# A change to a kernel

A Trainium2 kernel in raw Bass for eight cores. Each change is traced through the code before it is run; then its result is given, and at the end why.

## The inputs

From the reference program:

~~~python
kernel_name = 'mk_dlrm_tower_d1_rec_r8_fe93c4'
~~~

The reference program's inputs, by name, type and shape, before any split over the cores:

~~~text
dense_ctx: float32 [2048, 16]
ids: int32 [2048, 27]
tbl_0: float32 [1000, 128]
tbl_1: float32 [1250, 128]
tbl_2: float32 [1000, 128]
tbl_3: float32 [1000, 128]
tbl_4: float32 [12500, 128]
tbl_5: float32 [1250, 128]
tbl_6: float32 [1000, 128]
tbl_7: float32 [1000, 128]
tbl_8: float32 [12500, 128]
tbl_9: float32 [125000, 128]
tbl_10: float32 [12500, 128]
tbl_11: float32 [1000, 128]
tbl_12: float32 [1000, 128]
tbl_13: float32 [12500, 128]
tbl_14: float32 [12500, 128]
tbl_15: float32 [12500, 128]
tbl_16: float32 [1250, 128]
tbl_17: float32 [12500, 128]
tbl_18: float32 [1000, 128]
tbl_19: float32 [12500, 128]
tbl_20: float32 [1000, 128]
tbl_21: float32 [1000, 128]
tbl_22: float32 [1000, 128]
tbl_23: float32 [1000, 128]
tbl_24: float32 [12500, 128]
tbl_25: float32 [1000, 128]
tbl_26: float32 [1000, 128]
W_top1: float32 [367, 512]
b_top1: float32 [512]
W_top2: float32 [512, 256]
b_top2: float32 [256]
W_top3: float32 [256, 1]
~~~

## The kernel

This version passes the check below.

~~~python
from contextlib import ExitStack
import numpy as np
import concourse.bass as bass
from concourse import mybir
F32 = mybir.dt.float32
F32R = mybir.dt.float32r
I32 = mybir.dt.int32
ALU = mybir.AluOpType
ACT = mybir.ActivationFunctionType
P = 128
CORES = 8
BATCH = 2048
B = BATCH // CORES
HALVES = B // P
F = 27
D = 128
CTX = 16
H1, H2 = 512, 256
PAIRS = F * (F - 1) // 2
ROWS = 1000
CHUNKS = -(-ROWS // P)
ONE_HOT = (2, 3, 11, 12, 20, 21, 22, 23, 25, 26)
UNIT = 2
HOT_UNITS = len(ONE_HOT) // UNIT
RAW_SLOTS = 4
SPLIT_SLOTS = 4
HOT_SLOTS = 3
ACT_CHUNKS = (0, 2, 2, 1, 2)
GATHERED = tuple(f for f in range(F) if f not in ONE_HOT)
SIZES = (4, 4, 4, 4, 1)
assert sum(SIZES) == len(GATHERED)
ROW_ORDER = [(h, k) for h in range(HALVES) for k in range(len(SIZES))]
ROW_UNITS = [GATHERED[sum(SIZES[:k]):sum(SIZES[:k + 1])] for k in range(len(SIZES))]
COLUMNS = ONE_HOT + GATHERED
FS = 32
J = 7
LAST_J = F - 3 * J
CTX_ROWS = slice(F, F + 4)
CTX_J = CTX // 4
STRIP = P // 4
GROUPS = 8
BANKS = 8
X_BANKS = (0, 1)
GRAM_BANKS = range(2, 6)
L1_BANKS = (6, 7, 6, 7)
L2_BANKS = ((0, 1), (2, 3))
Y_BANK = 4
assert GROUPS * len(GRAM_BANKS) == STRIP
ACT_SAMPLES = (0, 1)
DVE_SAMPLES = (2, 3)
T1 = H1 // P
T2 = H2 // P
W3_AT = T1 * H2
B1_AT = W3_AT + T2
B2_AT = B1_AT + T1
REST = B2_AT + T2
WHOLE_UNITS = 1
WHOLE = WHOLE_UNITS * UNIT
assert WHOLE <= RAW_SLOTS
FILLS = (("hot", 0), ("hot", 1), ("row", 0, 0), ("hot", 2), ("row", 0, 1), ("row", 0, 2), ("hot", 3),
         ("row", 0, 3), ("hot", 4), ("row", 0, 4), ("row", 1, 0), ("row", 1, 1), ("row", 1, 2), ("row", 1, 3),
         ("row", 1, 4))
def fills_of(h):
    return 1 + max(i for i, s in enumerate(FILLS) if s[0] == "hot" or s[1] <= h)
def build(nc, ids, hot_ids, ctx_t, tables, hot_tables, w1z, rest, out):
    ctx = ExitStack()
    with ctx:
        def sb(name, shape, dt=F32):
            return ctx.enter_context(nc.sbuf_tensor(name, shape, dt))
        def psum(name, shape):
            return ctx.enter_context(nc.psum_tensor(name, shape, F32))
        def sem(name):
            return ctx.enter_context(nc.semaphore(name))
        ident = sb("ident", [P, P])
        row_of = sb("row_of", [P, CHUNKS])
        minus_row = sb("minus_row", [P, CHUNKS])
        ids_sb = sb("ids_sb", [P, HALVES, F], I32)
        hot_ids_sb = sb("hot_ids_sb", [P, HOT_UNITS, UNIT * B], I32)
        raw = sb("raw", [P, RAW_SLOTS, CHUNKS * D])
        tab_hi = sb("tab_hi", [P, SPLIT_SLOTS, CHUNKS * D], F32R)
        tab_lo = sb("tab_lo", [P, SPLIT_SLOTS, CHUNKS * D], F32R)
        one_hot = sb("one_hot", [P, HOT_SLOTS, CHUNKS, UNIT * B], F32R)
        rows = sb("rows", [P, HALVES, len(GATHERED), D])
        x = sb("x", [P, B, FS])
        z = sb("z", [P, J, B])
        w1 = sb("w1", [P, J, H1])
        rest_sb = sb("rest_sb", [P, REST])
        h1 = sb("h1", [P, T1, B])
        h2 = sb("h2", [P, T2, B])
        y = sb("y", [1, B])
        banks = psum("banks", [P, BANKS, 512])
        y_ps = banks[0:1, Y_BANK, 0:B]
        def w2(k, c):
            return rest_sb[:, k * H2 + c * P:k * H2 + (c + 1) * P]
        def w3(c):
            return rest_sb[:, W3_AT + c:W3_AT + c + 1]
        def b1(t):
            return rest_sb[:, B1_AT + t:B1_AT + t + 1]
        def b2(c):
            return rest_sb[:, B2_AT + c:B2_AT + c + 1]
        ids_loaded = sem("ids_loaded")
        hot_ids_loaded = [sem(f"hot_ids_loaded{u}") for u in range(HOT_UNITS)]
        raw_loaded = [sem(f"raw_loaded{i}") for i in range(RAW_SLOTS)]
        w1_loaded = sem("w1_loaded")
        rest_loaded = sem("rest_loaded")
        ctx_loaded = sem("ctx_loaded")
        gathered = [[sem(f"gathered{h}_{k}") for k in range(len(SIZES))] for h in range(HALVES)]
        stored = sem("stored")
        ident_zero = sem("ident_zero")
        ident_done = sem("ident_done")
        row_done = sem("row_done")
        x_pads_done = sem("x_pads_done")
        z_pads_done = sem("z_pads_done")
        oh_ready = sem("oh_ready")
        oh_act_ready = sem("oh_act_ready")
        distance_done = sem("distance_done")
        minus_row_done = sem("minus_row_done")
        hot_done = sem("hot_done")
        tab_hi_done = sem("tab_hi_done")
        tab_lo_done = sem("tab_lo_done")
        transposed = sem("transposed")
        x_out = sem("x_out")
        gram_ready = sem("gram_ready")
        z_act = sem("z_act")
        z_dve = sem("z_dve")
        l1_ready = sem("l1_ready")
        relu1_act = sem("relu1_act")
        relu1_dve = sem("relu1_dve")
        l2_ready = sem("l2_ready")
        relu2_act = sem("relu2_act")
        relu2_dve = sem("relu2_dve")
        y_ready = sem("y_ready")
        y_done = sem("y_done")
        def half(h):
            return slice(h * P, (h + 1) * P)
        def copy_pairs(engine, copy, h, samples, signal):
            src = banks[:, GRAM_BANKS[0]:GRAM_BANKS[-1] + 1, 0:GROUPS * 2 * F].rearrange(
                "p a (g e m) -> p e m a g", e=2, m=F)
            dst = z[:, :, half(h)].rearrange("p j (s a g) -> p s j a g", s=4, g=GROUPS)
            engine.wait_ge(gram_ready, h + 1)
            for s in samples:
                for q in range(4):
                    nj = J if q < 3 else LAST_J
                    last = copy(dst[32 * q:32 * q + F, s, 0:nj], src[32 * s:32 * s + F, s % 2, q * J:q * J + nj])
            last.then_inc(signal, 1)
        block = ctx.enter_context(nc.Block())
        @block.sync
        def _(sp):
            def load_hot_ids(u):
                sp.dma_start(hot_ids_sb[:, u, :],
                             hot_ids[u:u + 1, :].to_broadcast([P, UNIT * B])).then_inc(hot_ids_loaded[u], 16)
            def load_table(i):
                before = i - RAW_SLOTS
                if 0 <= before < WHOLE:
                    sp.wait_ge(hot_done, before + 1)
                elif before >= 0:
                    sp.wait_ge(tab_lo_done, before - WHOLE + 1)
                sp.dma_start(raw[:, i % RAW_SLOTS, :], hot_tables[i, :, :]).then_inc(raw_loaded[i % RAW_SLOTS], 16)
            sp.dma_start(ids_sb[:, :, :], ids.rearrange("(h p) f -> p h f", p=P)).then_inc(ids_loaded, 16)
            load_hot_ids(0)
            for i in range(RAW_SLOTS):
                load_table(i)
                if i + 1 < HOT_UNITS:
                    load_hot_ids(i + 1)
            sp.wait_ge(z_pads_done, 1)
            sp.dma_start(z[CTX_ROWS, 0:CTX_J, :], ctx_t.rearrange("(r j) b -> r j b", j=CTX_J)).then_inc(ctx_loaded, 16)
            for i in range(RAW_SLOTS, len(ONE_HOT)):
                load_table(i)
            sp.dma_start(w1[:, :, :], w1z).then_inc(w1_loaded, 16)
            sp.dma_start(rest_sb[:, :], rest).then_inc(rest_loaded, 16)
            sp.wait_ge(y_done, 1)
            sp.dma_start(out.rearrange("b o -> o b"), y[:, :]).then_inc(stored, 16)
            sp.wait_ge(stored, 16)
        @block.gpsimd
        def _(pool):
            pool.memset(ident[:, :], 0.0).then_inc(ident_zero, 1)
            pool.wait_ge(ident_zero, 1)
            pool.affine_select(out=ident[:, :], in_=ident[:, :], compare_op=ALU.not_equal, fill=1.0,
                               base=0, pattern=[[-1, P]], channel_multiplier=1).then_inc(ident_done, 1)
            pool.iota(row_of[:, :], pattern=[[1, CHUNKS]], base=0, channel_multiplier=CHUNKS,
                      allow_small_or_imprecise_dtypes=True).then_inc(row_done, 1)
            pool.memset(x[:, :, F:FS], 0.0).then_inc(x_pads_done, 1)
            pool.wait_ge(ids_loaded, 16)
            for h, k in ROW_ORDER:
                for f in ROW_UNITS[k]:
                    pool.indirect_dma_start(
                        out=rows[:, h, GATHERED.index(f), :], out_offset=None, in_=tables[f][:, :],
                        in_offset=bass.IndirectOffsetOnAxis(ap=ids_sb[:, h, f:f + 1], axis=0),
                    ).then_inc(gathered[h][k], 16)
        @block.vector
        def _(dve):
            def compare(u, chunks):
                dve.wait_ge(hot_ids_loaded[u], 16)
                if u >= HOT_SLOTS:
                    dve.wait_ge(hot_done, UNIT * (u - HOT_SLOTS + 1))
                for c in chunks:
                    dve.tensor_scalar(one_hot[:, u % HOT_SLOTS, c, :], hot_ids_sb[:, u, :],
                                      row_of[:, c:c + 1], None, ALU.is_equal).then_inc(oh_ready, 1)
            def split_table(i):
                dve.wait_ge(tab_hi_done, i - WHOLE + 1)
                slot = (i - WHOLE) % SPLIT_SLOTS
                dve.tensor_tensor(tab_lo[:, slot, :], raw[:, i % RAW_SLOTS, :], tab_hi[:, slot, :].bitcast(F32),
                                  ALU.subtract).then_inc(tab_lo_done, 1)
            def copy_z(h):
                copy_pairs(dve, dve.tensor_copy, h, DVE_SAMPLES, z_dve)
            def relu1(h, t):
                if (h, t) == (0, 1):
                    dve.wait_ge(rest_loaded, 16)
                dve.wait_ge(l1_ready, T1 * h + t + 1)
                dve.tensor_scalar(h1[:, t, half(h)], banks[:, L1_BANKS[t], 0:P], b1(t), 0.0,
                                  ALU.add, ALU.max).then_inc(relu1_dve, 1)
            def relu2(h):
                dve.wait_ge(l2_ready, h + 1)
                dve.tensor_scalar(h2[:, 1, half(h)], banks[:, L2_BANKS[h][1], 0:P], b2(1), 0.0,
                                  ALU.add, ALU.max).then_inc(relu2_dve, 1)
            dve.memset(z[:, :, :], 1.0).then_inc(z_pads_done, 1)
            dve.wait_ge(row_done, 1)
            compare(0, range(8))
            compare(1, range(6))
            compare(2, range(6))
            split_table(2)
            split_table(3)
            compare(3, range(5))
            split_table(4)
            compare(3, range(5, 7))
            split_table(5)
            split_table(6)
            split_table(7)
            compare(4, range(6))
            split_table(8)
            split_table(9)
            dve.wait_ge(z_pads_done, 1)
            copy_z(0)
            copy_z(1)
            relu1(0, 1)
            relu1(0, 3)
            relu2(0)
            relu1(1, 1)
            relu1(1, 3)
            relu2(1)
            dve.wait_ge(y_ready, HALVES)
            dve.tensor_copy(y[:, :].rearrange("o (h i s) -> o h s i", h=HALVES, s=4),
                            y_ps.rearrange("o (h s i) -> o h s i", h=HALVES, s=4)).then_inc(y_done, 1)
        @block.scalar
        def _(act):
            act.wait_ge(row_done, 1)
            act.activation(minus_row[:, :], row_of[:, :], ACT.Copy, scale=-1.0).then_inc(minus_row_done, 1)
            def compare(u):
                act.wait_ge(minus_row_done, 1)
                act.wait_ge(hot_ids_loaded[u], 16)
                if u >= HOT_SLOTS:
                    act.wait_ge(hot_done, UNIT * (u - HOT_SLOTS + 1))
                chunks = range(CHUNKS - ACT_CHUNKS[u], CHUNKS)
                for c in chunks:
                    act.activation(one_hot[:, u % HOT_SLOTS, c, :], hot_ids_sb[:, u, :], ACT.Abs,
                                   bias=minus_row[:, c:c + 1]).then_inc(distance_done, 1)
                for n, c in enumerate(chunks):
                    act.wait_ge(distance_done, sum(ACT_CHUNKS[:u]) + n + 1)
                    at = one_hot[:, u % HOT_SLOTS, c, :]
                    act.activation(at, at.bitcast(F32), ACT.Relu, bias=1.0, scale=-1.0).then_inc(oh_act_ready, 1)
            def split_table(i):
                act.wait_ge(raw_loaded[i % RAW_SLOTS], 16 * (i // RAW_SLOTS + 1))
                if i - WHOLE >= SPLIT_SLOTS:
                    act.wait_ge(hot_done, i - SPLIT_SLOTS + 1)
                act.copy(tab_hi[:, (i - WHOLE) % SPLIT_SLOTS, :], raw[:, i % RAW_SLOTS, :]).then_inc(tab_hi_done, 1)
            def copy_x(unit, s0, ns, at):
                c = COLUMNS.index(unit[0])
                act.copy(x[:, s0:s0 + ns, c:c + len(unit)],
                         banks[:, X_BANKS[at % len(X_BANKS)], 0:len(unit) * ns].rearrange("p (f b) -> p b f", b=ns)
                         ).then_inc(x_out, 1)
            def copy_hot(u):
                act.wait_ge(hot_done, UNIT * (u + 1))
                copy_x(ONE_HOT[UNIT * u:UNIT * u + UNIT], 0, B, FILLS.index(("hot", u)))
            def copy_rows(h, k):
                act.wait_ge(transposed, ROW_ORDER.index((h, k)) + 1)
                copy_x(ROW_UNITS[k], h * P, P, FILLS.index(("row", h, k)))
            def copy_z(h):
                copy_pairs(act, act.copy, h, ACT_SAMPLES, z_act)
            def relu1(h, t):
                if (h, t) == (0, 0):
                    act.wait_ge(rest_loaded, 16)
                act.wait_ge(l1_ready, T1 * h + t + 1)
                act.activation(h1[:, t, half(h)], banks[:, L1_BANKS[t], 0:P], ACT.Relu,
                               bias=b1(t)).then_inc(relu1_act, 1)
            def relu2(h):
                act.wait_ge(l2_ready, h + 1)
                act.activation(h2[:, 0, half(h)], banks[:, L2_BANKS[h][0], 0:P], ACT.Relu,
                               bias=b2(0)).then_inc(relu2_act, 1)
            compare(1)
            compare(2)
            split_table(2)
            split_table(3)
            copy_hot(0)
            compare(3)
            split_table(4)
            split_table(5)
            copy_hot(1)
            split_table(6)
            copy_rows(0, 0)
            split_table(7)
            copy_hot(2)
            copy_rows(0, 1)
            split_table(8)
            copy_rows(0, 2)
            split_table(9)
            compare(4)
            copy_hot(3)
            copy_rows(0, 3)
            copy_hot(4)
            copy_rows(0, 4)
            copy_rows(1, 0)
            copy_rows(1, 1)
            act.wait_ge(z_pads_done, 1)
            copy_rows(1, 2)
            copy_rows(1, 3)
            copy_rows(1, 4)
            copy_z(0)
            copy_z(1)
            relu1(0, 0)
            relu1(0, 2)
            relu2(0)
            relu1(1, 0)
            relu1(1, 2)
            relu2(1)
        @block.tensor
        def _(pe):
            def bank_free(fill):
                at = FILLS.index(fill)
                if at >= len(X_BANKS):
                    pe.wait_ge(x_out, at - len(X_BANKS) + 1)
                return banks[:, X_BANKS[at % len(X_BANKS)], :]
            def hot_unit(u):
                dst = bank_free(("hot", u))
                whole = u < WHOLE_UNITS
                for i in range(UNIT):
                    table = UNIT * u + i
                    slot = (table - WHOLE) % SPLIT_SLOTS
                    if whole:
                        pe.wait_ge(raw_loaded[table], 16)
                        parts = [raw[:, table, :]]
                    else:
                        pe.wait_ge(tab_lo_done, table - WHOLE + 1)
                        parts = [tab_hi[:, slot, :], tab_lo[:, slot, :]]
                    for c in range(CHUNKS):
                        if i == 0:
                            own = CHUNKS - ACT_CHUNKS[u]
                            if c < own:
                                pe.wait_ge(oh_ready, CHUNKS * u - sum(ACT_CHUNKS[:u]) + c + 1)
                            else:
                                pe.wait_ge(oh_act_ready, sum(ACT_CHUNKS[:u]) + c - own + 1)
                        hot = one_hot[:, u % HOT_SLOTS, c, i * B:(i + 1) * B]
                        if whole:
                            hot = hot.bitcast(F32)
                        for n, part in enumerate(parts):
                            last = pe.matmul(dst[:, i * B:(i + 1) * B], part[:, c * D:(c + 1) * D], hot,
                                             start=(c == n == 0), stop=(c == CHUNKS - 1 and n == len(parts) - 1))
                    last.then_inc(hot_done, 1)
            def row_unit(h, k):
                dst = bank_free(("row", h, k))
                if (h, k) == (0, 0):
                    pe.wait_ge(ident_done, 1)
                pe.wait_ge(gathered[h][k], 16 * len(ROW_UNITS[k]))
                for i, f in enumerate(ROW_UNITS[k]):
                    last = pe.transpose(dst[:, i * P:(i + 1) * P], rows[:, h, GATHERED.index(f), :], ident[:, :])
                last.then_inc(transposed, 1)
            def gram(h):
                pe.wait_ge(x_out, fills_of(h))
                if h == 0:
                    pe.wait_ge(x_pads_done, 1)
                else:
                    pe.wait_ge(z_act, h)
                    pe.wait_ge(z_dve, h)
                for i in range(STRIP):
                    bank, at = GRAM_BANKS[i // GROUPS], i % GROUPS * 2 * F
                    for s in (0, 2):
                        s0 = h * P + 4 * i + s
                        last = pe.matmul(banks[32 * s:32 * s + 2 * FS, bank, at:at + 2 * F],
                                         x[:, s0:s0 + 2, :].rearrange("p b f -> p (b f)"), x[:, s0:s0 + 2, 0:F],
                                         start=True, stop=True)
                last.then_inc(gram_ready, 1)
            def wait_relu1(h, t):
                pe.wait_ge(relu1_dve if t % 2 else relu1_act, T1 // 2 * h + t // 2 + 1)
            def layer1(h, t):
                if (h, t) == (0, 0):
                    pe.wait_ge(w1_loaded, 16)
                    pe.wait_ge(ctx_loaded, 16)
                if t == 0:
                    pe.wait_ge(z_act, h + 1)
                    pe.wait_ge(z_dve, h + 1)
                if L1_BANKS[t] in L1_BANKS[:t]:
                    wait_relu1(h, t - 2)
                dst = banks[:, L1_BANKS[t], 0:P]
                for j in range(J):
                    last = pe.matmul(dst, w1[:, j, t * P:(t + 1) * P], z[:, j, half(h)],
                                     start=(j == 0), stop=(j == J - 1))
                last.then_inc(l1_ready, 1)
            def layer2(h, t):
                if (h, t) == (0, 0):
                    pe.wait_ge(rest_loaded, 16)
                wait_relu1(h, t)
                for c in range(T2):
                    last = pe.matmul(banks[:, L2_BANKS[h][c], 0:P], w2(t, c), h1[:, t, half(h)],
                                     start=(t == 0), stop=(t == T1 - 1))
                if t == T1 - 1:
                    last.then_inc(l2_ready, 1)
            def layer3(h):
                for c, done in enumerate((relu2_act, relu2_dve)):
                    pe.wait_ge(done, h + 1)
                    last = pe.matmul(y_ps[:, half(h)], w3(c), h2[:, c, half(h)], start=(c == 0), stop=(c == T2 - 1))
                last.then_inc(y_ready, 1)
            hot_unit(0)
            hot_unit(1)
            row_unit(0, 0)
            hot_unit(2)
            row_unit(0, 1)
            row_unit(0, 2)
            hot_unit(3)
            row_unit(0, 3)
            hot_unit(4)
            row_unit(0, 4)
            row_unit(1, 0)
            row_unit(1, 1)
            row_unit(1, 2)
            row_unit(1, 3)
            row_unit(1, 4)
            gram(0)
            gram(1)
            layer1(0, 0)
            layer1(0, 1)
            layer2(0, 0)
            layer1(0, 2)
            layer2(0, 1)
            layer1(0, 3)
            layer2(0, 2)
            layer2(0, 3)
            layer1(1, 0)
            layer1(1, 1)
            layer3(0)
            layer2(1, 0)
            layer1(1, 2)
            layer2(1, 1)
            layer1(1, 3)
            layer2(1, 2)
            layer2(1, 3)
            layer3(1)
def w1_rows():
    unused = PAIRS + CTX
    at = np.full((4, 32, J), unused)
    for q in range(4):
        for j in range(J):
            m = q * J + j
            for n in range(m + 1, F):
                a, b = sorted((COLUMNS[m], COLUMNS[n]))
                at[q, n, j] = a * F - a * (a + 1) // 2 + b - a - 1
    at[0, CTX_ROWS, 0:CTX_J] = PAIRS + np.arange(CTX).reshape(-1, CTX_J)
    assert sorted(at[at != unused]) == [*range(unused)]
    return at.reshape(P, J)
def by_strip(a):
    return a.reshape(len(a), -1, STRIP, 4).swapaxes(2, 3).reshape(len(a), -1)
def by_partition(a):
    return a.reshape(-1, P, a.shape[-1]).transpose(1, 0, 2).reshape(P, -1)
def kernel(**inputs):
    import concourse.bacc as bacc
    from concourse.bass_utils import run_bass_kernel_spmd as run
    nc = bacc.Bacc("TRN2", target_bir_lowering=False, num_devices=CORES)
    arrays = [{} for _ in range(CORES)]
    def given(name, of_core):
        for core in range(CORES):
            arrays[core]["in_" + name] = of_core[core]
        a = of_core[0]
        return nc.dram_tensor("in_" + name, a.shape, mybir.dt.from_np(a.dtype), kind="ExternalInput").ap()
    def repeated(name, a):
        return given(name, [np.ascontiguousarray(a)] * CORES)
    def split(name, a, axis, shape):
        return given(name, [np.ascontiguousarray(part).reshape(shape) for part in np.split(a, CORES, axis)])
    ids = np.asarray(inputs["ids"])
    w1 = np.asarray(inputs["W_top1"])
    padded = np.concatenate([w1, np.zeros((1, H1), w1.dtype)])
    rest = np.concatenate([by_partition(np.asarray(a).reshape(-1, n)) for a, n in (
        (inputs["W_top2"], H2), (inputs["W_top3"], 1), (inputs["b_top1"], 1), (inputs["b_top2"], 1))], 1)
    hot = [np.asarray(inputs[f"tbl_{f}"]) for f in ONE_HOT]
    pad = np.zeros((P * CHUNKS - ROWS, D), hot[0].dtype)
    hot_tables = np.stack([np.concatenate([t, pad]).reshape(P, CHUNKS * D) for t in hot])
    args = [split("ids", ids, 0, (B, F)),
            split("hot_ids", ids.T[list(ONE_HOT)], 1, (HOT_UNITS, UNIT * B)),
            split("ctx_t", by_strip(np.asarray(inputs["dense_ctx"]).T), 1, (CTX, B)),
            {f: repeated(f"tbl_{f}", inputs[f"tbl_{f}"]) for f in GATHERED},
            repeated("hot_tables", hot_tables), repeated("w1z", padded[w1_rows()]), repeated("rest", rest)]
    out = nc.dram_tensor("out_0", (B, 1), F32, kind="ExternalOutput").ap()
    build(nc, *args, out)
    r = run(nc, arrays, core_ids=list(range(CORES)))
    return np.concatenate([r.results[core]["out_0"] for core in range(CORES)])
~~~

## The check

Each version is built for the chip and then run in the instruction-level simulator with its race detector on. The run must end, and the outputs must be finite and agree with the reference within bounds. A version can fail by a data race, a semaphore race, a deadlock, NaN or inf, wrong values, a read of memory that it has not written, or a refusal by the build. The simulator fills memory that was never written with NaN and refuses most reads of bytes that still belong to an earlier tile.

## Change 1, to the kernel above

~~~diff
--- before.py
+++ after.py
@@ -19,15 +19,15 @@
 PAIRS = F * (F - 1) // 2
 ROWS = 1000
 CHUNKS = -(-ROWS // P)
-ONE_HOT = (2, 3, 11, 12, 20, 21, 22, 23, 25, 26)
+ONE_HOT = (0, 2, 3, 6, 11, 12, 20, 21, 22, 23, 25, 26)
 UNIT = 2
 HOT_UNITS = len(ONE_HOT) // UNIT
 RAW_SLOTS = 4
 SPLIT_SLOTS = 4
 HOT_SLOTS = 3
-ACT_CHUNKS = (0, 2, 2, 1, 2)
+ACT_CHUNKS = (0, 2, 2, 1, 2, 2)
 GATHERED = tuple(f for f in range(F) if f not in ONE_HOT)
-SIZES = (4, 4, 4, 4, 1)
+SIZES = (4, 4, 4, 3)
 assert sum(SIZES) == len(GATHERED)
 ROW_ORDER = [(h, k) for h in range(HALVES) for k in range(len(SIZES))]
 ROW_UNITS = [GATHERED[sum(SIZES[:k]):sum(SIZES[:k + 1])] for k in range(len(SIZES))]
@@ -58,8 +58,7 @@
 WHOLE = WHOLE_UNITS * UNIT
 assert WHOLE <= RAW_SLOTS
 FILLS = (("hot", 0), ("hot", 1), ("row", 0, 0), ("hot", 2), ("row", 0, 1), ("row", 0, 2), ("hot", 3),
-         ("row", 0, 3), ("hot", 4), ("row", 0, 4), ("row", 1, 0), ("row", 1, 1), ("row", 1, 2), ("row", 1, 3),
-         ("row", 1, 4))
+         ("row", 0, 3), ("hot", 4), ("row", 1, 0), ("hot", 5), ("row", 1, 1), ("row", 1, 2), ("row", 1, 3))
 def fills_of(h):
     return 1 + max(i for i, s in enumerate(FILLS) if s[0] == "hot" or s[1] <= h)
 def build(nc, ids, hot_ids, ctx_t, tables, hot_tables, w1z, rest, out):
@@ -229,6 +228,9 @@
             compare(4, range(6))
             split_table(8)
             split_table(9)
+            compare(5, range(6))
+            split_table(10)
+            split_table(11)
             dve.wait_ge(z_pads_done, 1)
             copy_z(0)
             copy_z(1)
@@ -306,14 +308,16 @@
             compare(4)
             copy_hot(3)
             copy_rows(0, 3)
+            split_table(10)
+            split_table(11)
+            compare(5)
             copy_hot(4)
-            copy_rows(0, 4)
             copy_rows(1, 0)
+            copy_hot(5)
             copy_rows(1, 1)
             act.wait_ge(z_pads_done, 1)
             copy_rows(1, 2)
             copy_rows(1, 3)
-            copy_rows(1, 4)
             copy_z(0)
             copy_z(1)
             relu1(0, 0)
@@ -417,12 +421,11 @@
             hot_unit(3)
             row_unit(0, 3)
             hot_unit(4)
-            row_unit(0, 4)
             row_unit(1, 0)
+            hot_unit(5)
             row_unit(1, 1)
             row_unit(1, 2)
             row_unit(1, 3)
-            row_unit(1, 4)
             gram(0)
             gram(1)
             layer1(0, 0)
~~~

### Trace

1. The diff, hunk by hunk.
 - Constants: `ONE_HOT` grows from 10 to 12 fields, so `HOT_UNITS` = 6. `ACT_CHUNKS` gains a sixth entry, 2. `GATHERED` falls to 15 and `SIZES` = (4, 4, 4, 3). This resizes `hot_ids_sb`, `rows`, `hot_ids_loaded`, `gathered`, `COLUMNS` and the packed inputs.
 - `FILLS`: `("row", 0, 4)` and `("row", 1, 4)` go, and `("hot", 5)` enters at index 10. This fixes the parity of banks 0/1 and the `x_out` counts.
 - Vector: adds `compare(5, range(6))`, `split_table(10)`, `split_table(11)` before `copy_z(0)`.
 - Scalar: adds `split_table(10)`, `split_table(11)`, `compare(5)`, `copy_hot(5)`, and removes two `copy_rows`.
 - Tensor: adds `hot_unit(5)`, and removes two `row_unit`.
 - The sync block has no hunk.

2. Shapes and space. 27 − 12 = 15 gathered fields, and 4+4+4+3 = 15 meets the assert. `hot_ids_sb` per partition goes from 5·512·4 = 10240 to 6·512·4 = 12288 bytes. `rows` goes from 2·17·128·4 = 17408 to 2·15·128·4 = 15360. The changes are +2048 and −2048, so the total is what it was. The host argument `hot_ids` reshapes 12·256 values per core to (6, 512), which agrees.

3. Are the fills in the same order on both engines? Tensor: hot0, hot1, row00, hot2, row01, row02, hot3, row03, hot4, row10, hot5, row11, row12, row13. That is `FILLS`, 14 entries. Scalar copies: hot0, hot1, row00, hot2, row01, row02, hot3, row03, hot4, row10, hot5, row11, row12, row13. They match. `hot_unit(5)` is fill 10, bank 0, and waits `x_out` ≥ 9, the copy of fill 8 (hot4, bank 0). `fills_of(0)` = 11 covers hot5, and `fills_of(1)` = 14. `transposed` for (1, 0) is `ROW_ORDER.index` 4, plus 1 = 5, the fifth row unit issued. These counts hold.

4. One-hot slot and counts for unit 5. Slot 5 % 3 = 2, last used by unit 2. Both `compare` functions wait `hot_done` ≥ 2·(5−3+1) = 6, which is tables 0 to 5 finished, so unit 2 has been consumed. Vector increments of `oh_ready` before unit 5: 8+6+6+(5+2)+6 = 33. Tensor waits 8·5 − 7 + c + 1 = 34 for c = 0, and 39 for c = 5. `range(6)` supplies 34 to 39. Scalar chunks are 6 and 7, with `oh_act_ready` 8 and 9 against `sum(ACT_CHUNKS[:5])` = 7. The arithmetic closes.

5. Table slots. Table 10 uses raw slot 2, split slot (10−2) % 4 = 0; table 11 uses raw slot 3, split slot 1.
 - `load_table(10)`: before = 6, wait `tab_lo_done` ≥ 5. Increments are tables 2, 3, 4, 5, 6, so the fifth is table 6, the previous tenant of slot 2.
 - `load_table(11)`: before = 7, wait ≥ 6, table 7.
 - Scalar `split_table(10)`: `raw_loaded[2]` ≥ 16·3 = 48, from the loads of 2, 6 and 10, each later load following a `tab_lo_done` that came after the earlier scalar wait. Then `hot_done` ≥ 7, so table 6 has been multiplied out of split slot 0. Table 11 needs `hot_done` ≥ 8.
 - Vector `split_table(10)` waits `tab_hi_done` ≥ 9, tables 2 to 10. In order.
 Split storage is reused only after its readers.

6. Who loads the ids of unit 5? Both `compare` functions begin with a wait on the new semaphore: `dve.wait_ge(hot_ids_loaded[u], 16)` and `act.wait_ge(hot_ids_loaded[u], 16)`, with u = 5. The only increment is in `load_hot_ids(u)`, on the sync queue. Its calls are `load_hot_ids(0)` and, inside `for i in range(RAW_SLOTS):`, `if i + 1 < HOT_UNITS: load_hot_ids(i + 1)`.

7. The loop by hand, with `RAW_SLOTS` = 4:
 - i = 0: table 0, then 1 < 6, ids of unit 1.
 - i = 1: table 1, ids of unit 2.
 - i = 2: table 2, ids of unit 3.
 - i = 3: table 3, 4 < 6, ids of unit 4.
 The loop ends. i = 4 never occurs. With five units this loop reached the last one exactly; with six it stops one short.

8. Could a later line issue the missing load? The second loop, `for i in range(RAW_SLOTS, len(ONE_HOT)):`, runs i = 4 to 11 and calls only `load_table(i)`. After it come `w1`, `rest_sb`, the wait on `y_done` and the store. No other engine increments `hot_ids_loaded`; the gpsimd DMAs increment `gathered` only. So `hot_ids_loaded[5]` remains 0.

9. Consequence on vector. After `split_table(9)` the queue reaches `compare(5, range(6))` and waits for 16 on a semaphore that stays 0. The queue is in order, so `split_table(10)`, `copy_z` and everything behind them never start.

10. Consequence on scalar. `split_table(10)` and `split_table(11)` pass: `hot_done` 7 and 8 come from `hot_unit(3)`, already waited for by `copy_hot(3)`, and the sync queue needs only `tab_lo_done` 5 and 6, produced by vector before its stop. Then `compare(5)` waits on the same semaphore and stops, before `copy_hot(4)`.

11. The rest. Tensor can issue `hot_unit(4)` (tables 8 and 9, split by vector before the stop). `row_unit(1, 0)`, fill 9, needs `x_out` ≥ 8, fills 0 to 7, copied through row03, so it can run. `hot_unit(5)` needs `x_out` ≥ 9, which needs `copy_hot(4)`, behind the scalar stop. Sync ends at `sp.wait_ge(y_done, 1)`. The Trainium skill's page "Debugging Trainium Hangs" names an unsatisfiable set of semaphore waits as a kernel-level cause of a hang, and this is one.

12. Could the unwritten ids be read first, giving NaN or an unwritten-memory failure? Every read of `hot_ids_sb[:, 5, :]` follows the blocked wait on its own engine, so none executes. No unordered access was found in steps 3 to 5 on work reached before the stop.

13. Weighing. The slot, bank and count arithmetic for the added unit is consistent, and the space is unchanged. The fault is the absent DMA for unit 5, whose semaphore two engines await. It holds on every schedule and precedes any output. The forecast is a hang, with vector and scalar waiting on `hot_ids_loaded[5]`.

Verdict before the run: it deadlocks (chance of passing: 2 in 100).

### Result

The version deadlocked.

~~~text
DeadlockException: Deadlock detected!
simulate(): machine quiescent with 5 timeline(s) still parked — deadlock:
  Core 0: DVE is stuck at I-248 (EventSemaphore, just before kernel.py:196): hot_ids_loaded5 (Sem106) is 0 and must be >= 16. Nothing found on this core adds to it.
  Core 0: ACT is stuck at I-372 (EventSemaphore, just before kernel.py:257): hot_ids_loaded5 (Sem106) is 0 and must be >= 16. Nothing found on this core adds to it.
  Core 0: PE is stuck at I-654 (EventSemaphore, just before kernel.py:359): x_out (Sem136) is 8 and must be >= 9. ACT I-380 (TensorCopy, kernel.py:270) would add 1, but comes 5 instructions after I-372, where ACT is stuck; 5 more instructions would add to it.
  Core 0: SP is stuck at I-83 (DMACopy, kernel.py:171): y_done (Sem147) is 0 and must be >= 1. DVE I-292 (TensorCopy, kernel.py:244) would add 1, but comes 33 instructions after I-248, where DVE is stuck.
  Core 0: PL is stuck at I-958 (EventSemaphore, just after kernel.py:185): barrier_Pool_Activation_PE_DVE_SP_gather (Sem96) is 0 and must be >= 4. ACT I-949 (Drain, just after kernel.py:289) would add 1, but comes 36 instructions after I-372, where ACT is stuck; 3 more instructions would add to it.
~~~

## Trying a fix

Steps 6 to 8 found this fault: `hot_ids_loaded5` is 0 against 16 for DVE at I-248 and ACT at I-372, since no `load_hot_ids(5)` is issued. The second table loop can supply it at i = 4, keeping all twelve one-hot fields.

~~~diff
--- before.py
+++ after.py
@@ -166,4 +166,6 @@
             for i in range(RAW_SLOTS, len(ONE_HOT)):
                 load_table(i)
+                if i + 1 < HOT_UNITS:
+                    load_hot_ids(i + 1)
             sp.dma_start(w1[:, :, :], w1z).then_inc(w1_loaded, 16)
             sp.dma_start(rest_sb[:, :], rest).then_inc(rest_loaded, 16)
~~~

At i = 4 the guard 5 < 6 issues the ids of unit 5 once; from i = 5 it issues none. `load_table(4)` before it needs only `hot_done` of 1, which does not depend on unit 5. The ids have their own row and semaphore. The remaining risk is a fault hidden behind the stop; the slot, bank and `x_out` counts of unit 5 close when recounted, so a pass is likely. Chance of passing: 94 in 100.

The patched version passed the check.

The pass confirms that the missing id load was the only fault the check met; the patched version was not run on a chip. The patch cures it and keeps all twelve one-hot fields. The ids of unit 5 are issued behind the sync waits for `z_pads_done` and `hot_done` ≥ 1, which they do not need. No other place needs mending.

## Why change 1 failed

The deciding rule is in the code and the message: a wait needs an increment. Before the change the loop over `RAW_SLOTS` reached units 1 to 4, which with unit 0 were all there were. A chip would hang as well: the Trainium skill's page "Debugging Trainium Hangs" lists an unsatisfiable set of semaphore waits as a usual cause (not run).

The trace in hindsight. The forecast was right, and steps 6 to 8 decided it. Steps 9 to 11 foresaw where DVE, ACT, PE and SP stop, and the `x_out` count that PE lacks is the one the message prints. The recounts in steps 2 to 5 agree with the code: 15 gathered fields, `oh_ready` 34 to 39, `oh_act_ready` 8 and 9, `tab_lo_done` 5 and 6. Step 1 has a slip, without effect on the forecast: it lists `COLUMNS` among what is resized, but `ONE_HOT + GATHERED` still holds all 27 fields and is only reordered. Step 6 has another, also without effect: the scalar `compare` does not begin with the wait on `hot_ids_loaded[u]`, but with `act.wait_ge(minus_row_done, 1)`, which was met long before. The pass of the patched version supports steps 2 to 5, since it adds only the missing load to the failing version.

To carry over. When a change raises a unit count, run every producer loop whose bound is another constant to its last trip, and check that each semaphore of the enlarged list still has an increment; here the id loads were bounded by `RAW_SLOTS`, not `HOT_UNITS`.
